# A change to a kernel

A Trainium2 kernel in Tile for eight cores. Each change is traced through the code before it is run; then its result is given, and at the end why.

## The inputs

From the reference program:

~~~python
kernel_name = 'mk_hybrid_d1_jaxref_r8_21788d'
~~~

The reference program's inputs, by name, type and shape, before any split over the cores:

~~~text
L0_attn_a_x: bfloat16 [2, 1024, 256]
L0_attn_a_wq: bfloat16 [256, 256]
L0_attn_a_wk: bfloat16 [256, 64]
L0_attn_a_wv: bfloat16 [256, 64]
L0_attn_a_wo: bfloat16 [256, 256]
L0_attn_b_Wq: bfloat16 [256, 256]
L0_attn_b_bq: bfloat16 [256]
L0_attn_b_Wk: bfloat16 [256, 256]
L0_attn_b_bk: bfloat16 [256]
L0_attn_b_Wv: bfloat16 [256, 256]
L0_attn_b_bv: bfloat16 [256]
L0_attn_b_Wo: bfloat16 [256, 256]
L0_attn_b_bo: bfloat16 [256]
L0_ffn_w_gate_up: bfloat16 [2048, 256]
L0_ffn_w_down: bfloat16 [256, 1024]
~~~

## The kernel

This version passes the check below.

~~~python
from itertools import chain
import ml_dtypes
import numpy as np
import concourse.bass as bass
import concourse.tile as tile
from concourse import mybir
BF = mybir.dt.bfloat16
F32 = mybir.dt.float32
F16 = mybir.dt.float16
ACTF = mybir.ActivationFunctionType
ALU = mybir.AluOpType
AX = mybir.AxisListType
NEG = -1.0e30
PARTS = ((0, 160), (160, 256))
NSUB = (2, 1)
SPLIT = PARTS[0][1] // 32
BANKS = ((tuple(range(5)),), ((0, 1, 2, 7), (3, 4, 5, 6)))
def pieces(part, bank):
    lo, hi = PARTS[part]
    out, off = [], 0
    for j in BANKS[part][bank]:
        q0 = max(lo, 32 * j)
        out.append((j, off, q0 - lo, hi - q0))
        off += hi - q0
    return out, off
def _f16(a):
    return np.ascontiguousarray(a).astype(np.float16)
def _tables():
    freq = 10000.0 ** (-(np.arange(4) * (2.0 / 8)))
    row = np.arange(128) % 32
    d, quad = row // 4, row % 4
    sign = np.where(d % 2 == 0, -1.0, 1.0)
    def tab(pos, is_b):
        ph = pos[None, :] * freq[d // 2][:, None]
        return np.where(is_b[:, None], sign[:, None] * np.sin(ph), np.cos(ph))
    tk = tab(np.arange(1024).astype(np.float64), quad % 2 == 1)
    percore = np.zeros((4, 128, 256))
    mask = np.zeros((4, 128, 288))
    kap = np.arange(128)
    tau = np.arange(128) % 32
    kb = 4 * (kap % 32) + kap // 32
    for i in range(4):
        percore[i] = tab(4.0 * np.arange(256) + i, quad >= 2)
        mask[i, :, 0:128] = np.where(kap[None] <= 4 * tau[:, None] + i, 0, NEG)
        mask[i, :, 128:256] = np.where(kb[None] <= 4 * tau[:, None] + i, 0, NEG)
        mask[i, :, 256:288] = tau[:, None] == np.arange(32)[None]
    return _f16(tk), _f16(percore), mask.astype(ml_dtypes.bfloat16)
TICK = (850, 610)
class Side:
    def __init__(self, gen):
        self.gen, self.wake, self.over = gen, 0, False
    def step(self, now):
        if not self.over and now >= self.wake:
            try:
                self.wake = now + (next(self.gen) or 0)
            except StopIteration:
                self.over = True
    def drain(self):
        while not self.over:
            self.step(self.wake)
def input_shard_spec():
    return {"L0_attn_a_x": ("core_a", None, None)}
def kernel(tc, ins, outs):
    _Kernel(tc, ins, outs).run()
class _Kernel:
    def __init__(self, tc, ins, outs):
        self.tc, self.nc, self.ins, self.out = tc, tc.nc, ins, outs[0]
    def run(self):
        tc, nc = self.tc, self.nc
        with (
            tc.sbuf_pool(name="const", bufs=1) as cp,
            tc.sbuf_pool(name="work", bufs=2) as wp,
            tc.psum_pool(name="ps", bufs=1) as pp,
            tc.tile_pool(name="dram", bufs=1, space=bass.MemoryType.DRAM) as dp,
            nc.allow_non_contiguous_dma(reason="small bias loads"),
        ):
            self.cp, self.wp, self.pp, self.dp = cp, wp, pp, dp
            self.loads()
            self.acc = pp.tile([128, 2, 256], F32, name="acc", tag="acc", bufs=1)
            nc.vector.memset(self.acc[:], 0.0)
            self.nacc = 0
            self.pend = []
            self.held = False
            self.bank = None
            self.ybusy = True
            with tc.manual_schedule(engines={mybir.EngineType.PE, mybir.EngineType.DVE, mybir.EngineType.Activation, mybir.EngineType.Pool}):
                self.body()
    def drive(self, main, part, *sides):
        for _ in main:
            self.now += TICK[part]
            for side in sides:
                side.step(self.now)
    def together(self, goal, *others):
        while not goal.over:
            self.now += 100
            for q in (goal, *others):
                q.step(self.now)
    def body(self):
        self.now = 0
        self.done_at = []
        proj = Side(self.project_a())
        proj.step(0)
        first = Side(chain(self.tail_a(0), self.project_b(0)))
        self.drive(self.attention_a(0), 0, proj, first)
        proj.drain()
        self.drive(self.attention_a(1), 1, first)
        self.flush()
        second = Side(self.tail_a(1))
        self.together(first, second)
        self.drive(self.attention_b(0), 0, second)
        self.flush()
        first = Side(self.tail_b(0))
        self.together(second, first)
        proj = Side(self.project_b(1))
        proj.step(self.now)
        self.drive(self.attention_b(1), 1, proj, first)
        self.flush()
        second = Side(self.tail_b(1))
        self.together(second, first)
        first.drain()
    def loads(self):
        nc, cp, ins = self.nc, self.cp, self.ins
        tk_np, pc_np, mk_np = _tables()
        mk_d = nc.inline_tensor(mk_np, "masks")
        tk_d = nc.inline_tensor(tk_np, "rope_k")
        pc_d = nc.inline_tensor(pc_np, "percore")
        id_d = nc.inline_tensor(_f16(np.eye(128)), "ident")
        idb_d = nc.inline_tensor(np.eye(128).astype(ml_dtypes.bfloat16), "identb")
        self.pid = nc.partition_id()
        self.i = i = self.pid % 4
        self.b = self.pid // 4
        x = ins["L0_attn_a_x"]
        self.x_all = cp.tile([128, 8, 256], BF, name="x_all")
        xv = x[0].rearrange("(j p) d -> p j d", p=128)
        self.w3 = cp.tile([128, 2, 384], BF, name="w3")
        self.xT = cp.tile([128, 2, 1024], BF, name="xT")
        self.tk = cp.tile([128, 1024], F16, name="tk")
        self.pc = cp.tile([128, 256], F16, name="pc")
        self.mk = cp.tile([128, 288], BF, name="mk")
        self.ident = cp.tile([128, 128], F16, name="ident")
        S = SPLIT
        nc.sync.dma_start(out=self.x_all[:, 0:S], in_=xv[:, 0:S])
        for k, (n, a, b) in enumerate((("wk", 256, 320), ("wq", 0, 256), ("wv", 320, 384))):
            nc.scalar.dma_start(out=self.w3[:, :, a:b], in_=ins["L0_attn_a_" + n].rearrange("(c p) n -> p c n", p=128))
        nc.sync.dma_start_transpose(out=self.xT[:, :, 0 : 128 * S], in_=x[0, 0 : 128 * S])
        self.identb = cp.tile([128, 128], BF, name="identb")
        nc.scalar.dma_start(out=self.identb[:], in_=idb_d[:])
        nc.scalar.dma_start(out=self.tk[:], in_=tk_d[:])
        nc.sync.dma_start(out=self.x_all[:, S:8], in_=xv[:, S:8])
        nc.sync.dma_start_transpose(out=self.xT[:, :, 128 * S :], in_=x[0, 128 * S :])
        nc.sync.dma_start(out=self.ident[:], in_=id_d[:])
        nc.gpsimd.dma_start(
            out=self.pc[:], in_=pc_d[bass.ds(i, 1)].rearrange("o p f -> (o p) f")
        )
        nc.gpsimd.dma_start(
            out=self.mk[:], in_=mk_d[bass.ds(i, 1)].rearrange("o p f -> (o p) f")
        )
        self.ones = cp.tile([128, 128], BF, name="ones")
        nc.vector.memset(self.ones[:], 1.0 / 256)
        self.eps = cp.tile([128, 1], F32, name="eps")
        nc.vector.memset(self.eps[:], 1e-5)
        self.half = cp.tile([128, 8], F32, name="half")
        nc.vector.memset(self.half[:], -0.5)
        self.vauga = cp.tile([128, 8, 8, 32], BF, name="vauga")
        nc.vector.memset(self.vauga[:, :, :, 8:32], 1.0)
        warm = self.pp.tile([128, 128], F32, name="warm", tag="s", bufs=3)
        for _ in range(60):
            nc.tensor.matmul(warm[:], self.ones[:], self.ones[:], start=True, stop=True)
        zero = self.zero = cp.tile([128, 1024], BF, name="zero")
        nc.gpsimd.memset(zero[:], 0.0)
        self.on = [cp.tile([128, 16, 32], F16, name=f"on{k}") for k in range(2)]
        self.bqk = cp.tile([128, 2, 4], BF, name="bqk")
        self.wox = cp.tile([128, 8, 256], BF, name="wox")
        for t in (self.wox, *self.on, self.bqk):
            nc.gpsimd.memset(t[:], 0.0)
        self.x_own = []
        self.x2 = [None, None]
        self.hG = [None, None]
        self.sent = [False, False]
        self.KTb = cp.tile([128, 4, 1024], F16, name="KTb")
        self.QTb = cp.tile([128, 4, 256], F16, name="QTb")
        self.hB = cp.tile([128, 2, 1024], F16, name="hB")
        self.OTb = cp.tile([128, 4, 256], F16, name="OTb")
        self.vaugb = cp.tile([128, 8, 16, 32], BF, name="vaugb")
        self.rs = cp.tile([128, 8], F32, name="rsx")
        wo = ins["L0_attn_a_wo"].rearrange("(L g s d) n -> L g d s n", L=2, g=4, s=4)
        for L in range(2):
            for g in range(4):
                nc.sync.dma_start(out=self.wox[32 * g : 32 * g + 8, 4 * L : 4 * L + 4], in_=wo[L, g])
        self.wgu = cp.tile([128, 2, 2048], BF, name="wgu")
        nc.sync.dma_start_transpose(out=self.wgu[:], in_=ins["L0_ffn_w_gate_up"][:])
        self.wd = cp.tile([128, 8, 256], BF, name="wd")
        nc.sync.dma_start_transpose(out=self.wd[:], in_=ins["L0_ffn_w_down"][:])
        self.wqb, self.wkb = (cp.tile([128, 2, 512], BF, name=n) for n in ("wqb", "wkb"))
        for w, dst in (("Wq", self.wqb), ("Wk", self.wkb)):
            pad = self.dp.tile([16, 32 * 256], BF, name="pad" + w)
            nc.sync.dma_start(out=pad[:].rearrange("h (c f) -> (h c) f", c=8), in_=zero[:, 0:1024])
            nc.sync.dma_start(
                out=pad[:, 0:4096], in_=ins["L0_attn_b_" + w].rearrange("(h d) n -> h (d n)", d=16)
            )
            nc.sync.dma_start_transpose(out=dst[:], in_=pad[:].rearrange("h (d n) -> (h d) n", n=256))
        self.wvb = cp.tile([128, 2, 256], BF, name="wvb")
        nc.sync.dma_start_transpose(out=self.wvb[:], in_=ins["L0_attn_b_Wv"][:])
        pad = self.dp.tile([256, 512], BF, name="padWo")
        nc.sync.dma_start(out=pad[:].rearrange("(p c) f -> p (c f)", p=128), in_=zero[:, 0:1024])
        nc.sync.dma_start(
            out=pad[:].rearrange("n (h r) -> n h r", r=32)[:, :, 0:16],
            in_=ins["L0_attn_b_Wo"].rearrange("n (h d) -> n h d", d=16),
        )
        self.wob = cp.tile([128, 4, 256], BF, name="wob")
        nc.sync.dma_start_transpose(out=self.wob[:], in_=pad[:])
        for k, n in enumerate(("bq", "bk")):
            bv = ins["L0_attn_b_" + n].rearrange("(t g d) -> g d t", t=4, g=4)
            for g in range(4):
                nc.sync.dma_start(out=self.bqk[32 * g : 32 * g + 16, k], in_=bv[g])
        self.bvo = cp.tile([128, 2, 256], BF, name="bvo")
        nc.sync.dma_start(out=self.bvo[:, 0], in_=ins["L0_attn_b_bv"][:].partition_broadcast(128))
        nc.sync.dma_start(out=self.bvo[:, 1], in_=ins["L0_attn_b_bo"][:].partition_broadcast(128))
    def ybank(self, shape, name):
        return self.pp.tile(shape, F32, name=name, tag="y", bufs=1)
    def slot(self, shape, dt=F32, name="s"):
        return self.pp.tile(shape, dt, name=name, tag="s", bufs=3)
    def ln_T(self, src, part, tag, dt, dst):
        nc, wp = self.nc, self.wp
        ns = NSUB[part]
        n = (PARTS[part][1] - PARTS[part][0]) // ns
        st = wp.tile([n, ns, 6], F32, name="st" + tag, bufs=1)
        mv = wp.tile([n, ns, 2], F32, name="mv" + tag, bufs=1)
        rs = wp.tile([n, ns], F32, name="rs" + tag, bufs=1)
        h = wp.tile([n, ns, 256], dt, name="h" + tag, bufs=1)
        for k in range(ns):
            nc.vector.bn_stats(st[:, k], src[:, k])
        for k in range(ns):
            nc.vector.bn_aggr(mv[:, k], st[:, k])
        nc.gpsimd.tensor_scalar(rs[:], mv[:, :, 1], 1e-5, None, ALU.add)
        nc.gpsimd.tensor_tensor(rs[:], rs[:], self.half[0:n, 0:ns], ALU.pow)
        yield 900 + 1200 * ns // 2 + 700
        for k in range(ns):
            nc.vector.tensor_scalar(
                h[:, k], src[:, k], mv[:, k, 0:1], rs[:, k : k + 1], ALU.subtract, ALU.mult
            )
        yield 350 * ns + 100
        ps = self.slot([128, 2, 1024], dt, "tp")
        for k in range(ns):
            for c in range(2):
                nc.tensor.transpose(
                    ps[:, c, n * k : n * k + n], h[:, k, 128 * c : 128 * c + 128], self.ident[0:n, 0:n]
                )
        yield 500
        nc.vector.tensor_copy(dst[:], ps[:, :, 0 : n * ns])
        yield 500
    def attend(self, part, T, hd, kt, qt, vaug, kv_of, ot, mask, scale):
        banks = BANKS[part]
        for t in range(T):
            half = self.nacc % 2
            self.nacc += 1
            for b in range(len(banks)):
                p = self.scores(part, t, b, kt, qt, mask, scale)
                self.pend.append((part, t, b, p, half, hd, vaug, kv_of, ot, b == len(banks) - 1))
                yield
                if len(self.pend) > 2:
                    self.pv(*self.pend.pop(0))
                yield
    def warm(self, n):
        for k in range(n):
            for g in range(4):
                nc = self.nc
                nc.tensor.matmul(
                    self.acc[32 * g : 32 * g + 32, k % 2, 160:256],
                    self.zero[:, 0:32],
                    self.zero[:, 0:96],
                    start=False,
                    stop=False,
                    skip_group_check=True,
                )
    def flush(self):
        while self.pend:
            self.pv(*self.pend.pop(0))
    def scores(self, part, t, b, kt, qt, mask, scale):
        nc, wp = self.nc, self.wp
        lo, hi = PARTS[part]
        pcs, W = pieces(part, b)
        ps = [self.slot([128, 2, 512]) for _ in range(2)]
        for heads in ((0, 1), (2, 3)) if self.held else ((0, 1, 2, 3),):
            for j, off, q0, w in pcs:
                diag = 32 * j >= lo
                for g in heads if diag else ():
                    nc.tensor.matmul(
                        ps[g // 2][:, g % 2, off : off + 32],
                        mask[32 * g : 32 * g + 32],
                        self.mk[32 * g : 32 * g + 32, 256:288],
                        start=True,
                        stop=False,
                        skip_group_check=True,
                    )
                for g in heads:
                    nc.tensor.matmul(
                        ps[g // 2][:, g % 2, off : off + w],
                        kt(g, t, j),
                        qt[32 * g : 32 * g + 32, t, lo + q0 : hi],
                        start=not diag,
                        stop=True,
                        skip_group_check=True,
                    )
        out = []
        for pair in range(2):
            p = wp.tile([128, 2, W], BF, name="p", tag=f"p{part}", bufs=8)
            nc.scalar.activation(p[:], ps[pair][:, :, 0:W], ACTF.Exp, scale=scale)
            out.append(p)
        return out
    def pv(self, part, t, b, p, half, hd, vaug, kv_of, ot, last):
        nc, wp = self.nc, self.wp
        lo, hi = PARTS[part]
        nq = hi - lo
        acc = self.acc[:, half]
        jl = hi // 32 - 1
        pcs, W = pieces(part, b)
        for j, off, q0, w in pcs:
            for g in range(4):
                nc.tensor.matmul(
                    acc[32 * g : 32 * g + 32, q0:nq],
                    vaug[:, j, kv_of(g, t)],
                    p[g // 2][:, g % 2, off : off + w],
                    start=(j == 0),
                    stop=(j == jl),
                    skip_group_check=True,
                )
        self.warm(1)
        if not last or t % 2 == 0:
            return
        nb = nq // 32
        tr = wp.tile([128, 2 * nb, 32], F32, name="tr", tag=f"tr{part}")
        for k in range(2):
            nc.vector.transpose(
                tr[:, nb * k : nb * k + nb].rearrange("p a b -> p (a b)"), self.acc[:, k, 0:nq]
            )
        rl = wp.tile([128, 2 * nb, 1], F32, name="rl", tag=f"rl{part}")
        nc.vector.reciprocal(rl[:], tr[:, :, hd : hd + 1])
        on = self.on[t // 2 % 2]
        nc.vector.tensor_tensor(
            on[:, 0 : 2 * nb, 0:hd], tr[:, :, 0:hd], rl[:].to_broadcast([128, 2 * nb, hd]), ALU.mult
        )
        for k in range(2):
            nc.vector.transpose(
                ot[:, t - 1 + k, lo:hi], on[:, nb * k : nb * k + nb].rearrange("p a b -> p (a b)")
            )
        self.done_at += [self.now] * 2
    def out_proj(self, part, T, first, ot, w):
        lo, hi = PARTS[part]
        ns = NSUB[part]
        n = (hi - lo) // ns
        y = None
        for t in range(T):
            while len(self.done_at) <= first + t:
                yield 0
            if self.now < self.done_at[first + t] + 1900:
                yield self.done_at[first + t] + 1900 - self.now
            if y is None:
                while self.ybusy:
                    yield 0
                self.ybusy = True
                y = self.pp.tile([n, ns, 256], F32, name="y", tag="y", bufs=1)
            for a in range(ns):
                self.nc.tensor.matmul(
                    y[:, a],
                    ot[:, t, lo + n * a : lo + n * a + n],
                    w[:, t],
                    start=(t == 0 and a == 0),
                    stop=(t == T - 1),
                    skip_group_check=True,
                )
        return y
    def norm_ffn(self, x, part, dst, tag):
        nc, wp, pp = self.nc, self.wp, self.pp
        ns = NSUB[part]
        nq = PARTS[part][1] - PARTS[part][0]
        n = nq // ns
        hT = wp.tile([128, 2, nq], F16, name="hT" + tag, bufs=1)
        yield from self.ln_T(x, part, tag, F16, hT)
        hm = wp.tile([128, 8, nq], BF, name="hm" + tag, bufs=1)
        nb = 512 // (2 * nq)
        while self.ybusy or self.held:
            yield 0
        self.ybusy = self.held = True
        y = pp.tile([n, ns, 256], F32, name="y", tag="y", bufs=1)
        def down(ms, me):
            for m in range(ms, me):
                for a in range(ns):
                    nc.tensor.matmul(
                        y[:, a],
                        hm[:, m, n * a : n * a + n],
                        self.wd[:, m],
                        start=(m == 0 and a == 0),
                        stop=(m == 7),
                        skip_group_check=True,
                    )
        ps = self.slot([128, 2, 512], F32, "gu")
        L = nb * nq
        def gate_up(st):
            v = ps[:, st % 2, 0 : 2 * L].rearrange("p (k m q) -> p k m q", k=2, m=nb)
            for mm in range(nb):
                m = nb * st + mm
                for k in range(2):
                    for c in range(2):
                        nc.tensor.matmul(
                            v[:, k, mm],
                            self.wgu[:, c, 1024 * k + 128 * m : 1024 * k + 128 * m + 128],
                            hT[:, c],
                            start=(c == 0),
                            stop=(c == 1),
                        )
        def tanh(st):
            th = wp.tile([128, L], F32, name="th", tag=f"th{part}")
            nc.scalar.activation(th[:], ps[:, st % 2, 0:L], ACTF.Tanh, scale=0.5)
            return th
        def gating(st, th):
            sg = wp.tile([128, L], F32, name="sg", tag=f"sg{part}")
            nc.vector.scalar_tensor_tensor(sg[:], th[:], 1.0, ps[:, st % 2, 0:L], ALU.add, ALU.mult)
            nc.vector.tensor_tensor(
                hm[:, nb * st : nb * st + nb].rearrange("p m q -> p (m q)"), sg[:], ps[:, st % 2, L : 2 * L], ALU.mult
            )
        NS = 8 // nb
        late = len(self.pend) > 0
        for st in range(0, NS + 1, 2):
            if st < NS:
                gate_up(st)
                if not late:
                    ths = [tanh(st)]
                gate_up(st + 1)
                if late:
                    yield 500
                    ths = [tanh(st)]
                ths.append(tanh(st + 1))
            if st > 0:
                down(nb * (st - 2), nb * st)
            if st < NS:
                yield 500
                gating(st, ths[0])
                gating(st + 1, ths[1])
                if st + 2 == NS:
                    self.held = False
            yield 500
        nc.vector.scalar_tensor_tensor(dst[:], y[:], 0.5, x[:], ALU.mult, ALU.add)
        self.ybusy = False
    def project_a(self):
        nc, cp, wp = self.nc, self.cp, self.wp
        x = self.ins["L0_attn_a_x"]
        cm = self.slot([128, 384])
        for c in range(2):
            nc.tensor.matmul(cm[:], self.ones[:], self.w3[:, c], start=(c == 0), stop=(c == 1))
        wck = cp.tile([128, 2, 128], F16, name="wck")
        wcq = cp.tile([128, 2, 256], F16, name="wcq")
        def stats(a, b):
            mv = wp.tile([128, b - a, 2], F32, name="mvx", tag=f"mvx{a}", bufs=1)
            st = wp.tile([128, b - a, 6], F32, name="stx", tag=f"stx{a}", bufs=1)
            for j in range(a, b + 1):
                if j < b:
                    nc.vector.bn_stats(st[:, j - a], self.x_all[:, j])
                if j > a:
                    nc.vector.bn_aggr(mv[:, j - a - 1], st[:, j - a - 1])
            return mv
        rs = self.rs
        tkr = cp.tile([128, 1024], F16, name="tkr")
        pcr = cp.tile([128, 256], F16, name="pcr")
        xTo = cp.tile([128, 2, 256], BF, name="xTo")
        def spread(a, b):
            rh = wp.tile([128, 2, b - a], BF, name="rh", tag=f"rh{a}", bufs=1)
            nc.vector.tensor_copy(rh[:, 0], rs[:, a:b])
            nc.vector.tensor_tensor(rh[:, 1], rs[:, a:b], rh[:, 0], ALU.subtract)
            bc = self.slot([128, 8, 128]) if a == 0 else self.ybank([128, 4, 128], "bc")
            for j in range(b - a):
                for h in range(2):
                    nc.tensor.matmul(
                        bc[:, j],
                        rh[:, h, j : j + 1].to_broadcast([128, 128]),
                        self.identb[:],
                        start=(h == 0),
                        stop=(h == 1),
                    )
            return bc[:, 0 : b - a].rearrange("p j f -> p (j f)")
        def tables(a, b, bcf):
            nc.vector.tensor_tensor(tkr[:, 128 * a : 128 * b], self.tk[:, 128 * a : 128 * b], bcf, ALU.mult)
            nc.vector.tensor_tensor(
                pcr[:, 32 * a : 32 * b], self.pc[:, 32 * a : 32 * b], self.owned(bcf), ALU.mult
            )
        mv0 = stats(0, SPLIT)
        nc.scalar.activation(rs[:, 0:SPLIT], mv0[:, :, 1], ACTF.Sqrt, bias=self.eps[:])
        nc.vector.reciprocal(rs[:, 0:SPLIT], rs[:, 0:SPLIT])
        bcf = spread(0, SPLIT)
        nc.vector.tensor_tensor(
            wck[:], self.w3[:, :, 256:], cm[:, 256:].unsqueeze(1).to_broadcast([128, 2, 128]), ALU.subtract
        )
        nc.vector.tensor_tensor(
            wcq[:], self.w3[:, :, 0:256], cm[:, 0:256].unsqueeze(1).to_broadcast([128, 2, 256]), ALU.subtract
        )
        tables(0, SPLIT, bcf)
        wkx = cp.tile([128, 2, 2, 4, 8, 4], F16, name="wkx")
        for c in range(2):
            o = wkx[:, c].rearrange("p L g d (r q) -> p (L g d) r q", r=2)
            w = wck[:, c, 0:64]
            nc.scalar.copy(o[:, :, :, 0], w.unsqueeze(2).to_broadcast([128, 64, 2]))
            oe = wkx[:, c].rearrange("p L g (e f) (r q) -> p (L g e) f r q", f=2, r=2)
            we = w.rearrange("p (e f) -> p e f", f=2)
            for f in range(2):
                nc.scalar.copy(oe[:, :, f, :, 1], we[:, :, 1 - f : 2 - f].to_broadcast([128, 32, 2]))
        wqx = cp.tile([128, 2, 2, 4, 4, 8, 4], F16, name="wqx")
        for s in range(4):
            o = wqx[:, :, :, s].rearrange("p c L g d q -> p (c L) g d q")
            w = wcq[:].rearrange("p c (L g s d) -> p (c L) g s d", L=2, g=4, s=4)[:, :, :, s]
            nc.gpsimd.tensor_copy(o[:, :, :, :, 0:2], w.unsqueeze(4).to_broadcast([128, 4, 4, 8, 2]))
            we = w.rearrange("p k g (e f) -> p k g e f", f=2)
            oe = o.rearrange("p k g (e f) q -> p k g e f q", f=2)
            for f in range(2):
                nc.gpsimd.tensor_copy(
                    oe[:, :, :, :, f, 2:4], we[:, :, :, :, 1 - f : 2 - f].to_broadcast([128, 4, 4, 4, 2])
                )
        n0 = PARTS[0][1]
        for c in range(2):
            nc.scalar.copy(xTo[:, c, 0:n0], self.owned(self.xT[:, c, 0 : 4 * n0]))
        KT = self.KTa = cp.tile([128, 2, 1024], F16, name="KTa")
        QT = self.QTa = cp.tile([128, 8, 256], F16, name="QTa")
        self.OTa = cp.tile([128, 8, 256], F16, name="OTa")
        def keys(L):
            ps = self.slot([128, 2, 512], F32, "kps")
            for n in range(2):
                for c in range(2):
                    nc.tensor.matmul(
                        ps[:, n, 0 : 2 * n0],
                        wkx[:, c, L].rearrange("p g d q -> p (g d q)"),
                        self.xT[:, c, 2 * n0 * n : 2 * n0 * n + 2 * n0],
                        start=(c == 0),
                        stop=(c == 1),
                    )
            nc.vector.tensor_tensor(
                KT[:, L, 0 : 4 * n0].rearrange("p (n w) -> p n w", n=2),
                ps[:, :, 0 : 2 * n0],
                tkr[:, 0 : 4 * n0].rearrange("p (n w) -> p n w", n=2),
                ALU.mult,
            )
        def queries(t0, n, part, ps):
            lo, hi = PARTS[part]
            nq = hi - lo
            nbk, m = (ps.shape[1], n // ps.shape[1])
            v = ps[:, :, 0 : m * nq].rearrange("p b (m q) -> p b m q", m=m)
            for k in range(n):
                L, s = divmod(t0 + k, 4)
                for c in range(2):
                    nc.tensor.matmul(
                        v[:, k // m, k % m],
                        wqx[:, c, L, s].rearrange("p g d q -> p (g d q)"),
                        xTo[:, c, lo:hi],
                        start=(c == 0),
                        stop=(c == 1),
                    )
            nc.vector.tensor_tensor(
                QT[:, t0 : t0 + n, lo:hi].rearrange("p (b m) q -> p b m q", b=nbk),
                v,
                pcr[:, lo:hi].unsqueeze(1).unsqueeze(1).to_broadcast([128, nbk, m, nq]),
                ALU.mult,
            )
        def values(a, b):
            vps = self.ybank([128, 8, 64], "vps")
            for j in range(a, b):
                for c in range(2):
                    nc.tensor.matmul(
                        vps[:, j],
                        self.xT[:, c, 128 * j : 128 * j + 128],
                        wck[:, c, 64:128],
                        start=(c == 0),
                        stop=(c == 1),
                    )
            nc.vector.tensor_tensor(
                self.vauga[:, a:b, :, 0:8],
                vps[:, a:b].rearrange("p j (k d) -> p j k d", d=8),
                rs[:, a:b].unsqueeze(2).unsqueeze(3).to_broadcast([128, b - a, 8, 8]),
                ALU.mult,
            )
        for part, (lo, hi) in enumerate(PARTS):
            ns = NSUB[part]
            n = (hi - lo) // ns
            t = cp.tile([n, ns, 256], BF, name=f"x_own{part}")
            xo = x.rearrange("o (t r) d -> (o r) t d", r=4)
            for a in range(ns):
                nc.gpsimd.dma_start(
                    out=t[:, a],
                    in_=xo[bass.ds(self.i, 1), lo + n * a : lo + n * a + n].rearrange("o t d -> (o t) d"),
                )
            self.x_own.append(t)
        nc.gpsimd.memset(self.vaugb[:, :, :, 16:32], 1.0)
        keys(0)
        queries(0, 2, 0, self.slot([128, 1, 512], F32, "qps"))
        yield 0
        values(0, SPLIT)
        yield 0
        queries(2, 2, 0, self.ybank([128, 1, 512], "qps"))
        yield 1300
        mv1 = stats(SPLIT, 8)
        yield 0
        self.held = True
        keys(1)
        yield 1300
        queries(4, 4, 0, self.slot([128, 2, 512], F32, "qps"))
        for c in range(2):
            nc.gpsimd.tensor_copy(xTo[:, c, n0:], self.owned(self.xT[:, c, 4 * n0 :]))
        nc.gpsimd.tensor_scalar(rs[:, SPLIT:], mv1[:, :, 1], 1e-5, None, ALU.add)
        nc.gpsimd.tensor_tensor(rs[:, SPLIT:], rs[:, SPLIT:], self.half[:, SPLIT:], ALU.pow)
        yield 1300
        self.held = False
        bcf = spread(SPLIT, 8)
        yield 0
        tables(SPLIT, 8, bcf)
        yield 1300
        values(SPLIT, 8)
        yield 1300
        self.ybusy = False
        self.held = True
        nk = 4 * (256 - n0)
        ps = self.slot([128, 2, 512], F32, "kps")
        for L in range(2):
            for c in range(2):
                nc.tensor.matmul(
                    ps[:, L, 0:nk],
                    wkx[:, c, L].rearrange("p g d q -> p (g d q)"),
                    self.xT[:, c, 4 * n0 :],
                    start=(c == 0),
                    stop=(c == 1),
                )
        nc.vector.tensor_tensor(
            KT[:, :, 4 * n0 :], ps[:, :, 0:nk], tkr[:, 4 * n0 :].unsqueeze(1).to_broadcast([128, 2, nk]), ALU.mult
        )
        yield 1300
        queries(0, 8, 1, self.slot([128, 2, 512], F32, "qps"))
        yield 1300
        self.held = False
    def owned(self, ap):
        return ap.rearrange("p (t r) -> p t r", r=4)[:, :, bass.ds(self.i, 1)].rearrange("p t o -> p (t o)")
    def attention_a(self, part):
        KT = self.KTa
        return self.attend(
            part, 8, 8,
            lambda g, t, j: KT[32 * g : 32 * g + 32, t // 4, 128 * j : 128 * j + 128],
            self.QTa, self.vauga, lambda g, t: 4 * (t // 4) + g, self.OTa,
            self.mk[:, 0:128], 8 ** -0.5,
        )
    def tail_a(self, part):
        nc, cp, wp = self.nc, self.cp, self.wp
        lo, hi = PARTS[part]
        nq, ns = hi - lo, NSUB[part]
        n = nq // ns
        y = yield from self.out_proj(part, 8, 8 * part, self.OTa, self.wox)
        x1 = cp.tile([n, ns, 256], F32, name=f"x1_{part}")
        nc.vector.tensor_tensor(x1[:], y[:], self.x_own[part][:], ALU.add)
        self.ybusy = False
        x2 = self.x2[part] = cp.tile([n, ns, 256], F32, name=f"x2_{part}")
        yield from self.norm_ffn(x1, part, x2, f"f1{part}")
        hT3 = cp.tile([128, 2, nq], F16, name=f"hT3_{part}")
        yield from self.ln_T(x2, part, f"l3{part}", F16, hT3)
        hG = cp.tile([128, 8, 2 * nq], F16, name=f"hG{part}")
        self.bcast(hG, hT3[:].rearrange("p c f -> p (c f)"), f"h{part}")
        self.hG[part] = hG
        self.sent[part] = True
        QT = self.QTb
        for t2 in range(2):
            ps = self.slot([128, 2, 512], F32, "qb")
            for k in range(2):
                t = 2 * t2 + k
                for c in range(2):
                    nc.tensor.matmul(
                        ps[:, k, 0:nq],
                        self.wqb[:, c, 128 * t : 128 * t + 128],
                        hT3[:, c],
                        start=(c == 0),
                        stop=(c == 1),
                    )
            nc.vector.tensor_tensor(
                QT[:, 2 * t2 : 2 * t2 + 2, lo:hi],
                ps[:, :, 0:nq],
                self.bqk[:, 0, 2 * t2 : 2 * t2 + 2].unsqueeze(2).to_broadcast([128, 2, nq]),
                ALU.add,
            )
    def project_b(self, part):
        nc = self.nc
        lo, hi = PARTS[part]
        if part == 0:
            yield 3800
        hG, KT, hB = self.hG[part], self.KTb, self.hB
        j0, j1 = lo // 32, hi // 32
        src = hG[:, bass.ds(self.b * 4, 4)].rearrange("p r (c j f) -> p r c j f", c=2, f=32)
        for c in range(2):
            nc.vector.tensor_copy(
                hB[:, c, 128 * j0 : 128 * j1].rearrange("p (j r f) -> p j r f", r=4, f=32),
                src[:, :, c].rearrange("p r j f -> p j r f"),
            )
        nk = 128 * (j1 - j0)
        w = nk // 2 if nk > 512 else nk
        def keys(t):
            ps = self.slot([128, 2, 512], F32, "kb")
            for m in range(nk // w):
                for c in range(2):
                    nc.tensor.matmul(
                        ps[:, m, 0:w],
                        self.wkb[:, c, 128 * t : 128 * t + 128],
                        hB[:, c, 128 * j0 + w * m : 128 * j0 + w * m + w],
                        start=(c == 0),
                        stop=(c == 1),
                    )
            o = KT[:, t, 128 * j0 : 128 * j1].rearrange("p (m w) -> p m w", w=w)
            if t % 2 == 0:
                nc.scalar.activation(o, ps[:, 0 : nk // w, 0:w], ACTF.Identity, bias=self.bqk[:, 1, t : t + 1])
            else:
                nc.vector.tensor_scalar(o, ps[:, 0 : nk // w, 0:w], self.bqk[:, 1, t : t + 1], None, ALU.add)
        def values(a, b):
            ps = self.slot([128, 4, 256], F32, "vb")
            for j in range(a, b):
                for c in range(2):
                    nc.tensor.matmul(
                        ps[:, j - a],
                        hB[:, c, 128 * j : 128 * j + 128],
                        self.wvb[:, c],
                        start=(c == 0),
                        stop=(c == 1),
                    )
            nc.vector.tensor_tensor(
                self.vaugb[:, a:b, :, 0:16],
                ps[:, 0 : b - a].rearrange("p k (h d) -> p k h d", d=16),
                self.bvo[:, 0].rearrange("p (h d) -> p h d", d=16).unsqueeze(1).to_broadcast([128, b - a, 16, 16]),
                ALU.add,
            )
        keys(0)
        yield
        if part == 0:
            values(0, 3)
            yield
            values(3, 5)
        else:
            values(5, 8)
        for t in range(1, 4):
            yield
            keys(t)
    def bcast(self, every, mine, stream):
        n = mine.shape[0]
        with self.tc.collective(
            replica_groups=[list(range(8))], shared_outs=[every[:]], sems=1, stream=stream
        ) as cc:
            (recv,) = cc.sems
            cc.remote_dma_broadcast_einops(every[:], mine, remote_sem=recv, repeat="R p f -> S p R f")
            cc.wait_inc(recv, 16, acquire=[every[:]])
    def attention_b(self, part):
        KT = self.KTb
        return self.attend(
            part, 4, 16,
            lambda g, t, j: KT[32 * g : 32 * g + 32, t, 128 * j : 128 * j + 128],
            self.QTb, self.vaugb, lambda g, t: 4 * t + g, self.OTb,
            self.mk[:, 128:256], 0.25,
        )
    def tail_b(self, part):
        nc, cp = self.nc, self.cp
        lo, hi = PARTS[part]
        nq, ns = hi - lo, NSUB[part]
        n = nq // ns
        y = yield from self.out_proj(part, 4, 16 + 4 * part, self.OTb, self.wob)
        x2b = cp.tile([n, ns, 256], F32, name=f"x2b{part}")
        nc.gpsimd.tensor_tensor(
            x2b[:], self.x2[part][:], self.bvo[0:n, 1].unsqueeze(1).to_broadcast([n, ns, 256]), ALU.add
        )
        x3 = cp.tile([n, ns, 256], F32, name=f"x3_{part}")
        nc.vector.tensor_tensor(x3[:], y[:], x2b[:], ALU.add)
        self.ybusy = False
        xo = cp.tile([n, ns, 256], BF, name=f"xo{part}")
        yield from self.norm_ffn(x3, part, xo, f"f2{part}")
        G = cp.tile([n, 8, ns * 256], BF, name=f"G{part}")
        self.bcast(G, xo[:].rearrange("p a d -> p (a d)"), f"o{part}")
        ov = self.out[:, 4 * lo : 4 * hi].rearrange("b (a p i) d -> b a p i d", a=ns, i=4)
        Gv = G[:].rearrange("p (b i) (a d) -> p b a i d", b=2, a=ns)
        for b in range(2):
            for a in range(ns):
                (nc.sync, nc.scalar)[(a + b) % 2 if ns == 1 else a].dma_start(out=ov[b, a], in_=Gv[:, b, a])
~~~

## The check

Each version is built for the chip and then run in the instruction-level simulator with its race detector on. The run must end, and the outputs must be finite and agree with the reference within bounds. A version can fail by a data race, a semaphore race, a deadlock, NaN or inf, wrong values, a read of memory that it has not written, or a refusal by the build. The simulator fills memory that was never written with NaN and refuses most reads of bytes that still belong to an earlier tile. Tile gives a tile its slot at its first write; tiles of one tag take their slots in the order in which the code first writes them, while other ready work may be reordered; a deadlock over slots is found when the kernel is built. The race detector takes semaphore waits and drains, with what follows from them, as order. Queue order serves between TensorE's matmuls and transposes, except in the row-tile case below; on another engine it does not order a compute instruction's write after an earlier compute instruction's read, whatever the distance. It also counts as data races, when nothing orders them, two engines on one PSUM bank and 32-partition quadrant, reads included; two matmuls from different row tiles of one tiling mode into one bank and quadrant; and two Pool instructions in which different Q7 cores both read or both write the same 16 partitions, the cores being counted from each operand's start partition. A wait on an engine's compute instruction covers its earlier compute instructions. Most reads of SBUF or PSUM bytes last written under another tensor's name are refused, padding included.

## Change 1, to the kernel above

~~~diff
--- before.py
+++ after.py
@@ -11,8 +11,8 @@
 ALU = mybir.AluOpType
 AX = mybir.AxisListType
 NEG = -1.0e30
-PARTS = ((0, 160), (160, 256))
-NSUB = (2, 1)
+PARTS = ((0, 160), (160, 256), (0, 256))
+NSUB = (2, 1, 2)
 SPLIT = PARTS[0][1] // 32
 BANKS = ((tuple(range(5)),), ((0, 1, 2, 7), (3, 4, 5, 6)))
 def pieces(part, bank):
@@ -100,24 +100,20 @@
         self.done_at = []
         proj = Side(self.project_a())
         proj.step(0)
-        first = Side(chain(self.tail_a(0), self.project_b(0)))
-        self.drive(self.attention_a(0), 0, proj, first)
+        self.drive(self.attention_a(0), 0, proj)
         proj.drain()
-        self.drive(self.attention_a(1), 1, first)
+        tail = Side(self.tail_a(2))
+        self.drive(self.attention_a(1), 1, tail)
         self.flush()
-        second = Side(self.tail_a(1))
-        self.together(first, second)
-        self.drive(self.attention_b(0), 0, second)
+        tail.drain()
+        proj = Side(self.project_b(2))
+        proj.step(self.now)
+        self.drive(self.attention_b(0), 0, proj)
+        proj.drain()
+        tail = Side(self.tail_b(2))
+        self.drive(self.attention_b(1), 1, tail)
         self.flush()
-        first = Side(self.tail_b(0))
-        self.together(second, first)
-        proj = Side(self.project_b(1))
-        proj.step(self.now)
-        self.drive(self.attention_b(1), 1, proj, first)
-        self.flush()
-        second = Side(self.tail_b(1))
-        self.together(second, first)
-        first.drain()
+        tail.drain()
     def loads(self):
         nc, cp, ins = self.nc, self.cp, self.ins
         tk_np, pc_np, mk_np = _tables()
@@ -173,10 +169,8 @@
         self.wox = cp.tile([128, 8, 256], BF, name="wox")
         for t in (self.wox, *self.on, self.bqk):
             nc.gpsimd.memset(t[:], 0.0)
-        self.x_own = []
-        self.x2 = [None, None]
-        self.hG = [None, None]
-        self.sent = [False, False]
+        self.x2 = [None] * 3
+        self.hG = [None] * 3
         self.KTb = cp.tile([128, 4, 1024], F16, name="KTb")
         self.QTb = cp.tile([128, 4, 256], F16, name="QTb")
         self.hB = cp.tile([128, 2, 1024], F16, name="hB")
@@ -240,6 +234,7 @@
                 h[:, k], src[:, k], mv[:, k, 0:1], rs[:, k : k + 1], ALU.subtract, ALU.mult
             )
         yield 350 * ns + 100
+        self.warm(6)
         ps = self.slot([128, 2, 1024], dt, "tp")
         for k in range(ns):
             for c in range(2):
@@ -575,7 +570,7 @@
                 rs[:, a:b].unsqueeze(2).unsqueeze(3).to_broadcast([128, b - a, 8, 8]),
                 ALU.mult,
             )
-        for part, (lo, hi) in enumerate(PARTS):
+        for part, (lo, hi) in list(enumerate(PARTS))[2:]:
             ns = NSUB[part]
             n = (hi - lo) // ns
             t = cp.tile([n, ns, 256], BF, name=f"x_own{part}")
@@ -585,7 +580,7 @@
                     out=t[:, a],
                     in_=xo[bass.ds(self.i, 1), lo + n * a : lo + n * a + n].rearrange("o t d -> (o t) d"),
                 )
-            self.x_own.append(t)
+            self.x_own = {part: t}
         nc.gpsimd.memset(self.vaugb[:, :, :, 16:32], 1.0)
         keys(0)
         queries(0, 2, 0, self.slot([128, 1, 512], F32, "qps"))
@@ -647,7 +642,7 @@
         lo, hi = PARTS[part]
         nq, ns = hi - lo, NSUB[part]
         n = nq // ns
-        y = yield from self.out_proj(part, 8, 8 * part, self.OTa, self.wox)
+        y = yield from self.out_proj(part, 8, 8, self.OTa, self.wox)
         x1 = cp.tile([n, ns, 256], F32, name=f"x1_{part}")
         nc.vector.tensor_tensor(x1[:], y[:], self.x_own[part][:], ALU.add)
         self.ybusy = False
@@ -658,7 +653,6 @@
         hG = cp.tile([128, 8, 2 * nq], F16, name=f"hG{part}")
         self.bcast(hG, hT3[:].rearrange("p c f -> p (c f)"), f"h{part}")
         self.hG[part] = hG
-        self.sent[part] = True
         QT = self.QTb
         for t2 in range(2):
             ps = self.slot([128, 2, 512], F32, "qb")
@@ -681,8 +675,6 @@
     def project_b(self, part):
         nc = self.nc
         lo, hi = PARTS[part]
-        if part == 0:
-            yield 3800
         hG, KT, hB = self.hG[part], self.KTb, self.hB
         j0, j1 = lo // 32, hi // 32
         src = hG[:, bass.ds(self.b * 4, 4)].rearrange("p r (c j f) -> p r c j f", c=2, f=32)
@@ -692,7 +684,7 @@
                 src[:, :, c].rearrange("p r j f -> p j r f"),
             )
         nk = 128 * (j1 - j0)
-        w = nk // 2 if nk > 512 else nk
+        w = nk // 2
         def keys(t):
             ps = self.slot([128, 2, 512], F32, "kb")
             for m in range(nk // w):
@@ -727,14 +719,12 @@
                 ALU.add,
             )
         keys(0)
+        keys(1)
         yield
-        if part == 0:
-            values(0, 3)
-            yield
-            values(3, 5)
-        else:
-            values(5, 8)
-        for t in range(1, 4):
+        values(0, 4)
+        yield
+        values(4, 8)
+        for t in range(2, 4):
             yield
             keys(t)
     def bcast(self, every, mine, stream):
@@ -758,7 +748,7 @@
         lo, hi = PARTS[part]
         nq, ns = hi - lo, NSUB[part]
         n = nq // ns
-        y = yield from self.out_proj(part, 4, 16 + 4 * part, self.OTb, self.wob)
+        y = yield from self.out_proj(part, 4, 20, self.OTb, self.wob)
         x2b = cp.tile([n, ns, 256], F32, name=f"x2b{part}")
         nc.gpsimd.tensor_tensor(
             x2b[:], self.x2[part][:], self.bvo[0:n, 1].unsqueeze(1).to_broadcast([n, ns, 256]), ALU.add
~~~

### Trace

1. The hunks in order.
 - `PARTS` gains (0, 256) as index 2 and `NSUB` gains 2.
 - `body` runs one `tail_a(2)`, `project_b(2)` and `tail_b(2)`, and drops the flush between `attention_b(0)` and `attention_b(1)`.
 - `x2` and `hG` become lists of three; `sent` goes.
 - `ln_T` calls `self.warm(6)` on the acc bank.
 - `x_own` is loaded for index 2 only and held in a dict.
 - `out_proj` gets `first` 8 and 20.
 - `project_b` loses its 3800 delay, sets `w = nk // 2`, issues `keys(1)` early and splits values 0–4 and 4–8.

2. Indices of the third part. `BANKS` and `TICK` have two entries. Could index 2 reach them? `attend`, `scores` and `pv` get only the parts of `attention_a/b`, 0 and 1, and `drive` gets literal 0 or 1. `x2`, `hG` and `x_own` are all written at index 2 before the lines that later read index 2. No other printed line uses `sent`.

3. Shapes: nq=256, ns=2, n=128. The `x_own` loop makes one trip: two DMAs fill `t[:, 0]` and `t[:, 1]` from rows 0:128 and 128:256, 512 bytes per partition each. `ln_T` has `h` [128,2,256] F16 and the slot "tp" [128,2,1024] F16 of 4 KiB; transposes write columns 0:128 and 128:256 of each c, and the copy reads 0:256. Every byte read was written. `self.half[0:128, 0:2]` is inside [128,8].

4. `out_proj` in part 2. y is [128,2,256] F32, exactly 2 KiB, one bank. Only t=0, a=0 has start. Does a=1 accumulate onto stale data? The Trainium skill's PSUM page states that a first_mm clears the bits of the whole bank on the quadrants written; M=128 covers all four. So a=1, t=0 overwrites, and t=1..7 accumulate. The `ot` slices 0:128 and 128:256 straddle column 160, so both parts must be finished for that t.

5. Are they? `done_at` gets two entries per odd t: attention_a(0) gives 0..7, attention_a(1) 8..15, b(0) 16..19, b(1) 20..23. With first=8 the generator waits for entry 8+t, appended after the part 1 transposes into OTa. `pend` is first-in first-out, so part 0 of every t was issued before any part 1. The same holds for first=20, although b(0)'s last two entries (t=2, 3) now run during b(1). Order is respected.

6. Can a drain spin at build time? `tail.drain()` does not advance `self.now`. The time test in `out_proj` is an `if`, so it yields once. After `flush`, all 16 (or 24) entries exist. `ybusy` was cleared in `project_a`, which was drained before the tail started; `held` ended False there. `tail_a` clears `ybusy` after x1, then `norm_ffn` sets both and clears `held` at st+2==NS. No unending loop.

7. `norm_ffn`: nb = 512 // 512 = 1, L=256, NS=8. `gate_up(0)` fills ps[:,0,0:512], two 256-column groups, the first closed before the second starts; `gate_up(1)` fills the other bank. `late` is False: entries for t=6, 7 appear only in `flush`, which empties `pend`. st=0 computes gating 0, 1; st=2 overwrites the banks after their readers, earlier in code order, then runs down(0,2); st=6 gates 6, 7 and frees `held`; st=8 runs down(6,8). `hm` rows 0..7 are all written before use. The m=0, a=0 start again covers both y halves.

8. `warm(6)` writes acc columns 160:256 with start=False, K=128, four column tiles. Could it spoil a sum or meet a DVE reader? Scores' outputs lie elsewhere; pv columns end at 160 or 96, and the start flag is False, so no bits are cleared. In `tail_a` all pv are flushed first, and in `tail_b` likewise. The final transposes read the acc bank earlier in code order, and Tile's bank-level dependencies make PE wait for them. All these matmuls use K=128, so no second row tile enters the bank. `zero` is memset in `loads`.

9. `project_b(2)`: j0=0, j1=8, nk=1024, w=512. The copy takes `hG` as (c, j=8, f=32) into hB[:, c, 0:1024], complete. `hG[2]` exists because the tail is drained, and `wait_inc` acquires it. `keys` fills both banks of [128,2,512], and `o` is (m=2, w=512). `values(0,4)` fills [128,4,256], 4 KiB, two groups per bank, each closed before the next.

10. Does attention_b(0) read keys or values before they are written in code? The initial step issues keys(0) and keys(1). Scores t=0; yield 1 gives values(0,4); yield 2 gives values(4,8). Scores t=1; yield 3 gives keys(2); yield 4 gives keys(3). Scores t=2 follow. The first pv comes after scores t=2, when three are pending. All reads have earlier writers.

11. The missing flush. Entering b(1), `pend` holds b(0) t=2 and t=3. The first b(1) append makes three, and t=2 is popped with its own part and p tiles. Tags p0 and p1 have eight buffers each; at most three pending entries plus one new use eight. `nacc` is 20 at entry, even, so t parity still matches the acc half. The t=3 pv transposes both halves before the pv of b(1) t=0 starts. This suspicion closes.

12. Slots of tag s (three of two banks): tails now take them only after a flush, and `kb`/`vb` tiles are consumed by an ACT or DVE instruction issued directly after their matmuls. Under the fixed engine order each release precedes the next first write in code, so no slot cycle forms. PSUM stays 1+1+6 = 8 banks.

13. SBUF: one hG of 8192 bytes replaces 5120+3072; G falls from 8192+4096 to 8192; x1, x2 and x3 each drop the 1024-byte second tile. The space total shrinks.

14. Output: ov is (a=2, p=128, i=4) over rows 0:1024, and Gv is [128, b, a, i, d]; four DMAs cover both batches. The collectives use streams h2 and o2, one each, with their own destinations, and the wait of 16 per broadcast is untouched. `x2b` runs on Pool from SBUF operands at partition 0.

15. Weighing: the riskiest new access is PE's extra write into the acc bank beside DVE transposes, closed by issuing `warm(6)` after the reads within Tile's bank tracking. Second is the merged `ot` read, closed by `done_at` first=8/20. No fault was met; a pass is forecast.

Verdict before the run: it passes the check (chance of passing: 88 in 100).

### Result

The version passed the check.

## Why change 1 passed

A near version read memory that it had not written, or went out of bounds:

~~~text
concourse.bass_interp.WorkerFailure: Worker process crashed during simulation: 1 (exit code 1), 2 (exit code 1), 3 (exit code 1), 4 (exit code 1), 5 (exit code 1), 6 (exit code 1), 7 (exit code 1), 8 (exit code 1)
Worker 1 raised RuntimeError: Attempt to read data for sbuf tensor KTb_211 (id: 23) accessed memory that's uninitialized
(The other workers' errors are in this exception's `raised`, and on stderr.)
~~~

From that version to this one:

~~~diff
--- before.py
+++ after.py
@@ -720,9 +720,10 @@
             )
         keys(0)
+        keys(1)
         yield
         values(0, 4)
         yield
         values(4, 8)
-        for t in range(1, 4):
+        for t in range(2, 4):
             yield
             keys(t)
~~~

The place most easily broken is the interleaving of `project_b(2)` with `attention_b(0)`. Part 0 has one bank, so `attend` yields twice per t. The opening `proj.step(self.now)` runs the generator to its first `yield`, before `scores` for t=0.

Here that opening step issues `keys(0)` and `keys(1)`. The two yields of t=0 give `values(0, 4)` and `values(4, 8)`. Scores t=1 then read `KT[..., 1, ...]`, already written. The yields of t=1 give `keys(2)` and `keys(3)`, before scores t=2 and t=3. The first `pv` follows scores t=2, after all the values.

In the near version the opening step issued only `keys(0)`, and `range(1, 4)` put `keys(1)` on the third drive step, after scores t=1 in code order. Those scores therefore read the t=1 slice of `KTb` with no writer before them, and the message names `KTb_211` as uninitialized. In the near version t=1 is the only slice of `KTb` whose scores come before its `keys` call, so this is the read refused. Its later keys were in time: `keys(2)` came on step 4 and `keys(3)` on step 5, before scores t=2 and t=3.

The kernel before the change was protected by `self.together(first, second)`, which finished `project_b(0)` before `attention_b(0)`. In `attention_b(1)` two banks gave four yields per t. The deciding rule, code order of write before read, comes from the code; the uninitialized-read refusal from the message.

On a chip. No chip run of this version is shown, and a pass in the simulator leaves that open.

The trace in hindsight. The forecast was right. Step 10 decided it: it runs the yields and finds `keys(1)` before scores t=1, which is what the near version lacked, and `keys(2)`, `keys(3)` before scores t=2.

Step 11 is false in "at most three pending entries plus one new use eight": `pv` pops whenever `pend` exceeds two, so a new entry joins two, making three entries and six p tiles; eight buffers still suffice. Step 4 is loose where it says that the `ot` slices 0:128 and 128:256 straddle column 160: 0:128 lies wholly in part 0 and only 128:256 straddles, though the need for both parts stands.

The pass settles, for the simulator, the doubts over `warm(6)`, the merged `ot` reads and the missing flush. Step 15 ranked the `warm(6)` write as riskiest, while the near run failed on `KTb`.

To carry over. When a producer generator is stepped between the yields of its consumer, count the yields per consumer trip and check that each slice is issued before the trip that reads it, especially when a change stops finishing the producer first.
